# A change to a kernel

A Trainium2 kernel in raw Bass. Each change is traced through the code before it is run; then its result is given, and at the end why.

## The inputs

From the reference program:

~~~python
kernel_name = 'mk_xattn_seq_d1_seqx_r4_17b4b7'
_drawn_inputs = setup_inputs
def setup_inputs(seed: int=0):
    np.random.seed(seed)
    _w = jnp.asarray
    def _rec_inputs():
        import jax
        import jax.numpy as jnp
        _rk = jax.random.key(seed)
        x = -0.000719 + 1.001 * jax.random.normal(jax.random.fold_in(_rk, 1), (8, 512, 320), jnp.float32)
        _lenS = 512 - jax.random.randint(jax.random.fold_in(_rk, 7), (8,), 0, max(1, 512 // 4) + 1, jnp.int32)
        _lenS2 = 512 - jax.random.randint(jax.random.fold_in(_rk, 8), (8,), 0, max(1, 512 // 4) + 1, jnp.int32)
        _ctx_2048P = jax.random.normal(jax.random.fold_in(_rk, 11), (8, 16, 512), jnp.float32)
        _ctx_2048c = jax.random.dirichlet(jax.random.fold_in(_rk, 511), 0.3 * jnp.ones((16,), jnp.float32), (8, 512))
        _ctx_2048t = jnp.einsum('bsk,bkd->bsd', _ctx_2048c, _ctx_2048P)
        _ctx_2048t = _ctx_2048t * jax.lax.rsqrt(jnp.mean(jnp.square(_ctx_2048t)) + 1e-12) * 0.953939
        ctx_2048 = 0.00257118 + 0.99863 * (_ctx_2048t + 0.3 * jax.random.normal(jax.random.fold_in(_rk, 611), (8, 512, 512), jnp.float32))
        fside_S_0 = jax.random.uniform(jax.random.fold_in(_rk, 12), (512,), jnp.float32, 0.0, 0.999706)
        return (x, ctx_2048, fside_S_0)
    x, ctx_2048, fside_S_0 = _rec_inputs()
    def _L0_xattn_setup():
        import jax, jax.numpy as jnp
        import numpy as np
        HEADS = 20
        NUM_TOKENS = 4
        IP_SCALE = 1.0
        SEM_SCALE = 0.5
        RESCALE = 1.0
        EPS = 1e-12
        def _l2norm(x, axis=-1):
            n = jnp.sqrt(jnp.sum(x * x, axis=axis, keepdims=True))
            return x / jnp.maximum(n, EPS)
        key = jax.random.key(seed)
        ks = jax.random.split(key, 10)
        B, S, C = (2, 256, 320)
        T, E = (81, 512)
        inp = {'hidden_states': jax.random.normal(ks[0], (B, S, C), jnp.float32), 'encoder_hidden_states': jax.random.normal(ks[1], (B, T, E), jnp.float32), 'spatial_mask': jax.random.uniform(ks[2], (S,), jnp.float32), 'W_q': jax.random.normal(ks[3], (C, C), jnp.float32) * C ** (-0.5), 'W_k': jax.random.normal(ks[4], (E, C), jnp.float32) * E ** (-0.5), 'W_v': jax.random.normal(ks[5], (E, C), jnp.float32) * E ** (-0.5), 'W_k_ip': jax.random.normal(ks[6], (E, C), jnp.float32) * E ** (-0.5), 'W_v_ip': jax.random.normal(ks[7], (E, C), jnp.float32) * E ** (-0.5), 'W_out': jax.random.normal(ks[8], (C, C), jnp.float32) * C ** (-0.5), 'b_out': jnp.zeros((C,), jnp.float32)}
        return inp
    _L0_xattn_all = _L0_xattn_setup()
    _L0_xattn_in = {k: v for k, v in _L0_xattn_all.items() if k in ('W_q', 'W_k', 'W_v', 'W_k_ip', 'W_v_ip', 'W_out', 'b_out')}
    del _L0_xattn_all
    return {'x': x, 'ctx_2048': ctx_2048, 'fside_S_0': fside_S_0, 'L0_xattn_W_q': _L0_xattn_in['W_q'], 'L0_xattn_W_k': _L0_xattn_in['W_k'], 'L0_xattn_W_v': _L0_xattn_in['W_v'], 'L0_xattn_W_k_ip': _L0_xattn_in['W_k_ip'], 'L0_xattn_W_v_ip': _L0_xattn_in['W_v_ip'], 'L0_xattn_W_out': _L0_xattn_in['W_out'], 'L0_xattn_b_out': _L0_xattn_in['b_out']}
def setup_inputs(seed=0):
    import zlib
    import numpy as np
    out = dict(_drawn_inputs(seed))
    spreads = {'L0_xattn_b_out': (0.0, 0.1)}
    factors = {}
    for name, (base, spread) in spreads.items():
        noise = np.random.default_rng([zlib.crc32(name.encode()), seed]).standard_normal(out[name].shape)
        drawn = base * np.exp(spread * noise) if base else spread * noise
        out[name] = jnp.asarray(drawn.astype(out[name].dtype))
    for name, factor in factors.items():
        out[name] = (out[name] * factor).astype(out[name].dtype)
    return out
~~~

## The kernel

This version passes the check below. Parts that the changes do not touch are left out, as marked.

~~~python
import concourse.bass as bass
from concourse import mybir
from contextlib import ExitStack
def xattn_kernel(
    nc: bass.Bass,
    x: bass.AP,
    ctx: bass.AP,
    spatial_mask: bass.AP,
    w_q: bass.AP,
    w_k: bass.AP,
    w_v: bass.AP,
    w_k_ip: bass.AP,
# ... lines 13 to 16 left out
):
    fp32 = mybir.dt.float32
    fp16 = mybir.dt.float16
# ... lines 20 to 22 left out
    AX = mybir.AxisListType
    B, S, C = x.shape
    E = ctx.shape[2]
    N_IP = 4
    T = ctx.shape[1] - N_IP
# ... lines 28 to 33 left out
    P = 128
    ST = S // P
    TT = 4
    TP = T // TT
    ET = E // P
# ... lines 39 to 42 left out
    PROB_SCALE = 2.0 ** 14
    GRAM_TOP = 2.0 ** 14
    VW_PART = D + N_IP
    VCOLS = 2 * VW_PART + 1
    RCOLS = VW_PART + 1
    U_COLS = [T - TP * k for k in range(TT)]
    GH = [T * k for k in range(TT)]
    UL = [T * TT + sum(U_COLS[:k]) for k in range(TT)]
    U_ALL = T * TT + sum(U_COLS)
    PAIRS = [(0, 0), (1, 0), (2, 0), (0, 1), (1, 1), (0, 2)]
    KS = len(PAIRS) * D
    HEADS = B * H
    UNITS = HEADS * ST
# ... lines 56 to 64 stand in the diff
    u_parts = nc.dram_tensor("u_parts", [B, P, U_ALL], fp16).ap()
    stack = ExitStack()
    with stack:
        def sb(name, shape, dt):
            return stack.enter_context(nc.sbuf_tensor(name, shape, dt))
        def sem(name):
            return stack.enter_context(nc.semaphore(name))
        ident = sb("ident", [P, P], fp32)
        ident16 = sb("ident16", [P, P], fp16)
# ... lines 74 to 77 left out
        wq = sb("wq", [P, 2, NC, C], fp16)
        wkv = sb("wkv", [P, 2 * ET * (2 * C + N_IP)], fp16)
        wk = wkv[:, 0:2 * ET * C].rearrange("p (a e c) -> p a e c", a=2, e=ET)
        wvx = wkv[:, 2 * ET * C:].rearrange("p (a e c) -> p a e c", a=2, e=ET)
# ... lines 82 to 86 left out
        scale = sb("scale", [P, 4], fp32)
        kept_scale = sb("kept_scale", [P, B, 2], fp32)
        reduced = sb("reduced", [P, HEADS, ST, RCOLS], fp32)
        norms = sb("norms", [P, UNITS], fp32)
        x_sb = sb("x_sb", [P, 2, ST, C], fp32)
        u_sb = sb("u_sb", [P, 2, U_ALL], fp16)
        v_ring = sb("v_ring", [P, 2, GROUP, TT, VCOLS], fp16)
        probs = sb("probs", [P, PROB_RING, T], fp32)
        neg_max = sb("neg_max", [P, 4], fp32)
        exp_bias = sb("exp_bias", [P, 4], fp32)
        discard = sb("discard", [P, 2, E], fp32)
        out_raw = sb("out_raw", [P, 4, 2, VCOLS], fp32)
        v_sb = sb("v_sb", [P, H, TT, VCOLS], fp16)
# ... lines 100 to 107 stand in the diff
        q_full = work[:, 0:NC * S].rearrange("p (c s) -> p c s", c=NC)
        resid = work[:, NC * S:2 * NC * S].rearrange("p (r s) -> p r s", r=3)
        sem_parts = sb("sem_parts", [TP, 2, TT, N_IP], fp16)
        gram_hi2 = sb("gram_hi2", [TP, 2, T - TP], fp16)
# ... lines 112 to 128 left out
        ctx_t = carve(P, ET * T).bitcast(fp16).rearrange("p (a e t) -> p a e t", a=2, e=ET)
        x_t = carve(P, NC * S).bitcast(fp16).rearrange("p (a c s) -> p a c s", a=2, c=NC)
        wv_raw = carve(P, ET * C).rearrange("p (e c) -> p e c", e=ET)
        ipn_t = carve(P, ET * ALLIP).bitcast(fp16).rearrange("p (a e i) -> p a e i", a=2, e=ET)
# ... lines 133 to 137 left out
        over_probs = probs[:, :, :].rearrange("p s t -> p (s t)")
        wk_raw = over_probs[:, 0:ET * C].rearrange("p (e c) -> p e c", e=ET)
        wq_raw = over_probs[:, ET * C:(ET + NC) * C].rearrange("p (m c) -> p m c", m=NC)
        w_squares = [late[:, n * ET * C:(n + 1) * ET * C].rearrange("p (e c) -> p e c", c=C) for n in range(3)]
        ip_squares = late[0:ALLIP, 3 * ET * C:3 * ET * C + E]
        NS, U = 2 * ST * C, H * ST
        text = late[:, 0:NS].rearrange("p (a s c) -> p a s c", a=2, s=ST)
        square, root = (late[:, NS + n * UNITS:NS + (n + 1) * UNITS] for n in range(2))
        inv_sum = late[:, NS + 2 * UNITS:NS + 2 * UNITS + 2 * U].rearrange("p (a u) -> p a u", a=2)
# ... lines 147 to 151 left out
        ip_probs_t = sb("ip_probs_t", [96, 2, S], fp32)
        over_u = u_sb[:, :, :].rearrange("p a c -> p (a c)").bitcast(fp32)
        y_sb = over_u[:, 0:ST * C].rearrange("p (s c) -> p s c", s=ST)
        ip_probs = over_u[:, ST * C:ST * C + 2 * ST * HIP].rearrange("p (a s c) -> p a s c", a=2, s=ST)
        bank = [stack.enter_context(nc.psum_tensor(f"bank{j}", [P, 512], fp32)) for j in range(8)]
# ... lines 157 to 164 stand in the diff
        ip_weights_loaded = sem("ip_weights_loaded")
        wq_loaded = sem("wq_loaded")
        wq_padded = sem("wq_padded")
        wk_loaded = sem("wk_loaded")
# ... lines 169 to 208 left out
        values_loaded = [sem(f"values_loaded{n}") for n in range(2)]
        u_loaded = sem("u_loaded")
        flat_padded = sem("flat_padded")
        scores_filled = sem("scores_filled")
# ... lines 213 to 223 stand in the diff
        out_drained = sem("out_drained")
        head_reduced = sem("head_reduced")
        square_ready = sem("square_ready")
        root_ready = sem("root_ready")
# ... lines 228 to 260 left out
        CTX_COL, X_COL, Q_COL, K_COL = range(4)
        V_DOWN, SEM_DOWN = 2.0 ** -16, 2.0 ** -13
        IN_TOP = 2.0 ** 14
        GRAM_SCALE = GRAM_TOP / IN_TOP ** 2
# ... lines 265 to 270 left out
        def apart(eng):
            eng.sem_inc(unwatched, 1)
        def need(eng, signal, count):
            if not isinstance(count, int) or count > 0:
# ... lines 275 to 294 stand in the diff
            for a0, copies in ((0, 3), (3, 2), (5, 1)):
                eng.dma_start(q_ring[a0 * D:(a0 + copies) * D, n], q_parts[b, 0:copies, :, heads, :].rearrange("a d h s -> (a d) h s"))\
                   .then_inc(group_loaded[n], 16)
            for part, (a0, copies) in enumerate(((0, 3), (3, 2), (5, 1))):
                eng.dma_start(k_ring[a0 * D:(a0 + copies) * D, n],
                              k_parts[b, part, :, heads, :].unsqueeze(0).broadcast_to([copies, D, GROUP, T]))\
                   .then_inc(group_loaded[n], 16)
        def load_values(eng, b, i, n):
            eng.dma_start(v_ring[:, n].rearrange("p h k c -> p h (k c)"),
                          v_parts[b, bass.ds(i * GROUP, GROUP), :, :].rearrange("h p c -> p h c")).then_inc(values_loaded[n], 16)
        @block.sync
        def _(sp):
            x_in = x.rearrange("b (s p) c -> b p s c", p=P)
            def load_ctx(b):
                for k in range(TT):
                    sp.dma_start(ctx_sb[:, k, :], ctx[b, k * TP:k * TP + P, :]).then_inc(ctx_loaded, 16)
            sp.dma_start(x_sb[:, 0], x_in[0]).then_inc(x_loaded, 16)
            load_ctx(0)
            for b in range(B):
                sp.dma_start(ip_rows[b * N_IP:(b + 1) * N_IP, 0, :], ctx[b, T:T + N_IP, :]).then_inc(ip_loaded, 16)
            sp.dma_start(wk_ip, w_k_ip.rearrange("(e p) c -> p e c", p=P)).then_inc(ip_weights_loaded, 16)
            sp.dma_start(wv_ip, w_v_ip.rearrange("(e p) c -> p e c", p=P)).then_inc(ip_weights_loaded, 16)
            def store_batch(b):
                for t in range(2 * NC):
                    c0, cn = CT[t % NC]
                    sp.wait_ge(parts_split, R1 + 2 * NC * b + t + 1)
                    dst = (q_parts if t < NC else k_parts)[b].rearrange("a d h s -> (d h) a s")[c0:c0 + cn]
                    n = S if t < NC else T
                    sp.dma_start(dst, parts[0:cn, t, :, 0:n]).then_inc(parts_saved, 16)
                sp.wait_ge(sem_step, 2 * (b + 1))
                sp.dma_start(v_parts[b].rearrange("h p c -> p h c"), v_sb[:, :, :, :].rearrange("p h k c -> p h (k c)"))\
                  .then_inc(v_saved, 16)
                sp.wait_ge(bank_drained[GT_JOB[0]], use(GT_JOB, b))
                sp.wait_ge(bank_drained[G_JOB[-1][0]], use(G_JOB[-1], b))
                sp.dma_start(u_parts[b], u_sb[:, 1, :]).then_inc(u_saved, 16)
            def next_batch(b):
                sp.wait_ge(bank_filled[XT_JOB[-1][0]], use(XT_JOB[-1], b))
                sp.dma_start(x_sb[:, 0], x_in[b + 1]).then_inc(x_loaded, 16)
                sp.wait_ge(bank_filled[CT_JOB[-1][0]], use(CT_JOB[-1], b))
                load_ctx(b + 1)
                store_batch(b)
            sp.wait_ge(row_max_ready, 1)
            next_batch(0)
            with sp.Fori(1, B - 1) as b:
                next_batch(b)
            store_batch(B - 1)
            sp.wait_ge(parts_saved, 1 + 16 * 2 * NC * B)
            sp.wait_ge(v_saved, 1 + 16 * B)
            sp.wait_ge(u_saved, 1 + 16 * B)
            sp.wait_ge(bank_filled[IPS_JOB[0]], use(IPS_JOB, B - 1))
            for n in range(2):
                load_group(sp, 0, n, n)
                load_values(sp, 0, n, n)
            for par in range(2):
# ... lines 349 to 366 stand in the diff
                sp.dma_start(x_sb[:, par], x_in[b]).then_inc(x_reloaded[par], 16)
            out_v = out.rearrange("b (s p) c -> b p s c", p=P)
            def store_y(b):
                for s in range(ST):
                    sp.wait_ge(y_ready, ST * b + s + 1)
                    sp.dma_start(out_v[b, :, s, :], y_sb[:, s, :]).then_inc(y_stored, 16)
            load_x(0, 0)
            load_x(1, 1)
            with sp.Fori(0, B // 2 - 1) as pair:
# ... lines 376 to 380 left out
            sp.wait_ge(y_stored, 16 * ST * B)
        @block.gpsimd
        def _(pool):
            nc.gpsimd.memset(ident[:, :], 0.0).then_inc(consts_made, 1)
# ... lines 385 to 391 left out
            nc.gpsimd.memset(u_sb[:, 1, :], 0.0).then_inc(consts_made, 1)
            nc.gpsimd.memset(spreadmask[:, :, :], 0.0).then_inc(consts_made, 1)
            pool.wait_ge(consts_made, 10)
            nc.gpsimd.affine_select(out=ident[:, :], in_=ident[:, :], compare_op=ALU.not_equal, fill=1.0, base=0,
# ... lines 396 to 419 left out
            def batch(b, first):
                for t in range(2 * NC):
                    cn = CT[t % NC][1]
                    n = S if t < NC else T
                    pool.wait_ge(mid_split, 2 * NC * b + t + 1)
                    nc.gpsimd.tensor_tensor(parts[0:cn, t, 2, 0:n], resid[0:cn, t % R1, 0:n], parts[0:cn, t, 1, 0:n],
                                            ALU.subtract).then_inc(parts_split, 1)
                if first:
# ... lines 428 to 430 left out
                apart(pool)
# ... lines 432 to 435 left out
                apart(pool)
# ... lines 437 to 440 left out
            with pool.Fori(1, B) as b:
                batch(b, False)
            pool.wait_ge(kip_ready, B)
            block_diagonal(vip_bd, vip).then_inc(vip_bd_ready, 1)
# ... lines 445 to 458 stand in the diff
                raw = out_raw[:, 2 * slot:2 * slot + 2].rearrange("p a u c -> p (a u) c")
                nc.gpsimd.tensor_copy(reduced[:, g, :, VW_PART:RCOLS], raw[:, :, VCOLS - 1:VCOLS])
                nc.gpsimd.tensor_tensor(reduced[:, g, :, 0:VW_PART], raw[:, :, 0:VW_PART],
                                        raw[:, :, VW_PART:2 * VW_PART], ALU.add).then_inc(head_reduced, 1)
# ... lines 463 to 479 stand in the diff
            def step(b, par, free):
                if free:
                    pool.wait_ge(text_t_filled, (NC + 1) * (b - 1))
                    apart(pool)
                    apart(pool)
                pool.wait_ge(inv_sum_ready, b + 1)
                apart(pool)
                red_b = reduced[:, bass.ds(b * H, H), :, 0:D]
                inv_b = inv_sum[:, par, :].rearrange("p (h s) -> p h s", s=ST)
                nc.gpsimd.tensor_tensor(text[:, par].rearrange("p s (h d) -> p h s d", d=D), red_b,
                                        inv_b.unsqueeze(3).broadcast_to([P, H, ST, D]), ALU.mult)\
# ... lines 491 to 497 left out
        def _(act):
# ... lines 499 to 507 left out
            def scale_root(b):
                act.wait_ge(top_ready, b + 1)
                nc.scalar.activation(top[:, 1, :], top[:, 0, :], ACT.Sqrt, scale=IN_TOP ** -2).then_inc(top_root_ready, 1)
            act.wait_ge(w_top_ready, 1)
            nc.scalar.activation(w_top[:, 1, :], w_top[:, 0, :], ACT.Sqrt, scale=IN_TOP ** -2).then_inc(w_root_ready, 1)
# ... lines 513 to 517 left out
            def weight_first(w, raw, n):
                nc.scalar.activation(w[:, 0, :, 0:C], raw, ACT.Identity, scale=w_scale[:, n:n + 1]).then_inc(w_hi_split, 1)
            weight_first(wq, wq_raw, 2)
            def ip_tokens():
# ... lines 522 to 525 left out
                nc.scalar.activation(ipn_t[:, 0], bank[1][:, 0:ET * ALLIP].rearrange("p (e i) -> p e i", e=ET),
                                     ACT.Copy, scale=IN_TOP).then_inc(ipn_hi_split, 1)
                act.wait_ge(bank_drained[1], ip_use(1))
            def batch(b, first, last):
                act.wait_ge(bank_drained[SCALE_JOB[0]], use(SCALE_0, 0) if first else use(SCALE_JOB, b - 1))
                apart(act)
                for t in range(IN_TILES):
                    j = (XT_JOB + CT_JOB)[t]
                    act.wait_ge(bank_filled[j[0]], use(j, b))
                    if t < NC:
                        cn = CT[t][1]
                        nc.scalar.activation(x_t[0:cn, 0, t, :], bank[j[0]][0:cn, 0:S], ACT.Identity,
                                             scale=scale[0:cn, X_COL:X_COL + 1]).then_inc(in_hi_split, 1)
                    else:
                        nc.scalar.activation(ctx_t[:, 0, t - NC, :], bank[j[0]][:, 0:T], ACT.Identity,
                                             scale=scale[:, CTX_COL:CTX_COL + 1]).then_inc(in_hi_split, 1)
# ... lines 542 to 550 left out
                def middle(t):
# ... lines 552 to 554 left out
                    nc.scalar.activation(parts[0:cn, t, 1, 0:n], resid[0:cn, t % R1, 0:n], ACT.Copy).then_inc(mid_split, 1)
                act.wait_ge(parts_saved, 1 + 16 * 2 * NC * b)
                for t in range(2 * NC):
                    j, c0, cn = (Q_JOB + K_JOB)[t], *CT[t % NC]
                    act.wait_ge(bank_filled[j[0]], use(j, b))
                    if t < NC:
                        nc.scalar.activation(q_full[0:cn, t, :], bank[j[0]][0:cn, 0:S], ACT.Identity,
                                             scale=scale[0:cn, Q_COL:Q_COL + 1]).then_inc(q_full_ready, 1)
                        nc.scalar.activation(parts[0:cn, t, 0, 0:S], bank[j[0]][0:cn, 0:S], ACT.Identity,
                                             scale=scale[0:cn, Q_COL:Q_COL + 1]).then_inc(hi_split, 1)
                    else:
                        nc.scalar.activation(parts[0:cn, t, 0, 0:T], bank[j[0]][0:cn, 0:T], ACT.Identity,
                                             scale=scale[0:cn, K_COL:K_COL + 1]).then_inc(hi_split, 1)
# ... lines 568 to 573 left out
                for k in range(TT):
# ... lines 575 to 577 left out
                    nc.scalar.activation(v_k[:, :, 0:D], bank[j[0]][0:TP, 0:C].rearrange("p (h d) -> p h d", d=D), ACT.Copy,
                                         scale=V_DOWN)
                    nc.scalar.activation(sem_parts[:, 0, k, :], bank[j[0]][0:TP, C:C + N_IP], ACT.Copy,
                                         scale=SEM_DOWN).then_inc(v_hi_split, 1)
# ... lines 582 to 589 left out
                for k in range(TT):
                    j, n = G_JOB[k], U_COLS[k]
                    act.wait_ge(bank_filled[j[0]], use(j, b))
                    nc.scalar.activation(u_sb[0:TP, 1, GH[k] + k * TP:GH[k] + T], bank[j[0]][0:TP, 0:n], ACT.Copy,
                                         scale=GRAM_SCALE).then_inc(gram_hi_split, 1)
                    if n > TP:
                        if k >= 2:
                            act.wait_ge(bank_drained[G_JOB[k - 2][0]], use(G_JOB[k - 2], b))
                        nc.scalar.activation(gram_hi2[:, k % 2, 0:n - TP], bank[j[0]][0:TP, TP:n], ACT.Copy,
                                             scale=2.0 * GRAM_SCALE).then_inc(gram_hi2_split, 1)
# ... lines 600 to 602 left out
                for k in range(1, TT):
                    src = bank16(GT_JOB[0])[0:TP, GT_COL[k]:GT_COL[k] + k * P].rearrange("p (i t) -> p i t", t=P)[:, :, 0:TP]
                    last_copy = nc.scalar.activation(u_sb[0:TP, 1, GH[k]:GH[k] + k * TP].rearrange("p (i t) -> p i t", t=TP), src, ACT.Copy)
# ... lines 606 to 611 left out
            act.wait_ge(v_saved, 1 + 16 * B)
            act.wait_ge(u_saved, 1 + 16 * B)
            def shift(rnd, j):
                rnd, j = at(rnd, j)
                act.wait_ge(row_max_found, ROUND * rnd + j + 1)
# ... lines 617 to 648 stand in the diff
                    n = j // (ROUND // 2)
                    if j % (ROUND // 2) == LOAD_AT and not (first and n == 0) and not (last and n == 1):
                        free = 1 - n
                        act.wait_ge(scores_filled, ROUND * rnd + n * ROUND // 2)
                        act.wait_ge(unit_done, ROUND * rnd + n * ROUND // 2)
# ... lines 654 to 656 left out
                    if j == 15 and half == 0 and u_par is not None:
                        act.wait_ge(quad_filled, ROUND * rnd)
                        act.dma_start(u_sb[:, u_par, :], u_parts[b + 1]).then_inc(u_loaded, 16)
            units(0, 0, 0, None, True, False)
            units(1, 0, 1, None, False, False)
            with act.Fori(0, B // 2 - 1) as pair:
                for par in range(2):
                    for half in range(2):
                        units(4 * pair + 2 + 2 * par + half, 2 * pair + 1 + par, half, par, False, False)
# ... lines 666 to 671 stand in the diff
            nc.scalar.activation(root, square, ACT.Sqrt).then_inc(root_ready, 1)
            def ip_exps(b):
                act.wait_ge(ip_fused, b + 1)
                nc.scalar.activation(ip_exp, fused, ACT.Exp, scale=SEM_SCALE).then_inc(ip_exp_ready, 1)
            def step(b, par):
                for c, (c0, cn) in enumerate(CT):
                    act.wait_ge(text_t_filled, (NC + 1) * b + c + 1)
                    nc.scalar.activation(text_t[0:cn, par, c, :], bank[c][0:cn, 0:S], ACT.Copy).then_inc(text_t_ready, 1)
                act.wait_ge(text_t_filled, (NC + 1) * b + NC + 1)
                nc.scalar.activation(ip_probs_t[0:HIP, par, :], bank[NC][0:HIP, 0:S], ACT.Copy).then_inc(text_t_ready, 1)
            ip_exps(0)
            for b in range(B):
                act.wait_ge(vw_filled, b + 1)
                nc.scalar.activation(vw[0:HIP, b, :], bank[b][0:HIP, 0:C], ACT.Copy).then_inc(vw_ready, 1)
# ... lines 686 to 693 left out
        def _(dve):
            def squares(b):
                for n_done, k in enumerate([*range(TT, TT + ST), *range(TT)]):
# ... lines 697 to 703 left out
                    nc.vector.scalar_tensor_tensor(discard[0:pn, k % 2, 0:n], a, 1.0, a, ALU.mult, ALU.mult,
                                                   accum_out=sumsq[0:pn, k:k + 1]).then_inc(sumsq_ready, 1)
                dve.wait_ge(sumsq_ready, (TT + ST) * (b + 1))
                nc.vector.tensor_reduce(row_max[0:TP, 0:1], sumsq[0:TP, 0:TT], AX.X, ALU.max)
                nc.vector.tensor_reduce(row_max[:, 1:2], sumsq[:, TT:TT + ST], AX.X, ALU.max).then_inc(row_max_ready, 1)
# ... lines 709 to 722 left out
            def spread_scales(job, job_b, b):
# ... lines 724 to 726 left out
                nc.vector.tensor_copy(scale[:, :], bank[job[0]][:, 0:4]).then_inc(bank_drained[job[0]], 1)
# ... lines 728 to 731 left out
            for n, raw, loaded, count in ((2, wq_raw, wq_loaded, 32), (0, wk_raw, wk_loaded, 16), (1, wv_raw, wv_loaded, 16)):
                dve.wait_ge(loaded, count)
                nc.vector.scalar_tensor_tensor(w_squares[n][:, 0:raw.shape[1], :], raw, 1.0, raw, ALU.mult, ALU.mult,
                                               accum_out=w_sums[:, n:n + 1]).then_inc(w_sums_ready, 1)
            dve.wait_ge(ip_loaded, 16 * B)
            nc.vector.scalar_tensor_tensor(ip_squares, ip_rows[:, 0, :], 1.0, ip_rows[:, 0, :], ALU.mult, ALU.mult,
                                           accum_out=ip_stat[:, 0:1]).then_inc(ip_step, 1)
# ... lines 739 to 746 left out
            nc.vector.tensor_scalar(w_top[:, 2, 0:1], w_top[:, 1, 0:1], SCALE, None, ALU.mult).then_inc(w_row_ready, 1)
            nc.vector.tensor_scalar(w_top[:, 2, 1:2], w_top[:, 1, 1:2], 1.0 / V_DOWN, None, ALU.mult).then_inc(w_row_ready, 1)
# ... lines 749 to 753 left out
            def weight_rest(w, raw, col, nth):
                dve.wait_ge(w_hi_split, nth)
                nc.vector.scalar_tensor_tensor(w[:, 1, :, 0:C], raw, w_scale[:, col:col + 1], w[:, 0, :, 0:C], ALU.mult,
                                               ALU.subtract).then_inc(w_split, 1)
            weight_rest(wq, wq_raw, 2, 1)
            def ip_norms():
# ... lines 760 to 764 left out
                nc.vector.scalar_tensor_tensor(ip_stat[:, 4:5], ip_stat[:, 0:1], ip_stat[:, 3:4], ip_stat[:, 2:3], ALU.mult,
                                               ALU.add).then_inc(ip_step, 1)
                dve.wait_ge(ip_step, 4)
                nc.vector.tensor_scalar(ip_stat[:, 5:6], ip_stat[:, 4:5], 0.5, EPS, ALU.mult, ALU.max).then_inc(ip_step, 1)
# ... lines 769 to 771 left out
                nc.vector.tensor_scalar(ip_rows[:, 1, :], ip_rows[:, 0, :], ip_stat[:, 6:7], None, ALU.mult).then_inc(ip_step, 1)
            def ip_tokens():
                dve.wait_ge(ipn_hi_split, 1)
                nc.vector.scalar_tensor_tensor(ipn_t[:, 1], bank[1][:, 0:ET * ALLIP].rearrange("p (e i) -> p e i", e=ET), IN_TOP,
                                               ipn_t[:, 0], ALU.mult, ALU.subtract).then_inc(bank_drained[1], 1)
# ... lines 777 to 788 left out
            def batch(b, first, last):
                for t in range(IN_TILES):
                    j = (XT_JOB + CT_JOB)[t]
                    dve.wait_ge(in_hi_split, IN_TILES * b + t + 1)
                    if t < NC:
                        cn = CT[t][1]
                        nc.vector.scalar_tensor_tensor(x_t[0:cn, 1, t, :], bank[j[0]][0:cn, 0:S], scale[0:cn, X_COL:X_COL + 1],
                                                       x_t[0:cn, 0, t, :], ALU.mult, ALU.subtract).then_inc(bank_drained[j[0]], 1)
                    else:
                        nc.vector.scalar_tensor_tensor(ctx_t[:, 1, t - NC, :], bank[j[0]][:, 0:T], scale[:, CTX_COL:CTX_COL + 1],
                                                       ctx_t[:, 0, t - NC, :], ALU.mult, ALU.subtract).then_inc(bank_drained[j[0]], 1)
# ... lines 800 to 817 left out
                for k in range(TT):
# ... lines 819 to 824 left out
                    nc.vector.scalar_tensor_tensor(sem_parts[:, 1, k, :], bank[j[0]][0:TP, C:C + N_IP], SEM_DOWN,
                                                   sem_parts[:, 0, k, :], ALU.mult, ALU.subtract).then_inc(bank_drained[j[0]], 1)
                    if k == 1 and not last:
                        squares(b + 1)
                def gram(k):
                    j, n = G_JOB[k], U_COLS[k]
                    full = bank[j[0]]
                    dve.wait_ge(gram_hi_split, TT * b + k + 1)
                    if n > TP:
                        dve.wait_ge(gram_hi2_split, (TT - 1) * b + k + 1)
                        nc.vector.scalar_tensor_tensor(u_sb[0:TP, 1, UL[k] + TP:UL[k] + n], full[0:TP, TP:n], 2.0 * GRAM_SCALE,
                                                       gram_hi2[:, k % 2, 0:n - TP], ALU.mult, ALU.subtract)
                    nc.vector.scalar_tensor_tensor(u_sb[0:TP, 1, UL[k]:UL[k] + TP], full[0:TP, 0:TP], GRAM_SCALE,
                                                   u_sb[0:TP, 1, GH[k] + k * TP:GH[k] + (k + 1) * TP],
                                                   ALU.mult, ALU.subtract).then_inc(bank_drained[j[0]], 1)
# ... lines 840 to 852 left out
                    gram(k)
            batch(0, True, False)
            with dve.Fori(1, B - 1) as b:
                batch(b, False, False)
# ... lines 857 to 892 stand in the diff
            dve.wait_ge(late_loaded, 16 * (1 + B))
            dve.wait_ge(root_ready, 1)
            fused3 = fused.rearrange("p (u n) -> p u n", n=N_IP)
            exp3 = ip_exp.rearrange("p (u n) -> p u n", n=N_IP)
# ... lines 897 to 900 left out
            def elem(b, par, free):
                step = ELEM * b
                done = [0]
                def then(ins):
                    ins.then_inc(elem_step, 1)
                    done[0] += 1
                    dve.wait_ge(elem_step, step + done[0])
                sums = reduced[:, bass.ds(b * H, H), :, RCOLS - 1].rearrange("p h s -> p (h s)")
                if free:
                    dve.wait_ge(text_ready, b - 1)
                    apart(dve)
                then(nc.vector.reciprocal(inv_sum[:, par, :], sums))
                nc.vector.tensor_scalar(inv_sum[:, par, :], inv_sum[:, par, :], kept_scale[:, b, 0:1], None, ALU.mult)\
                  .then_inc(inv_sum_ready, 1)
                guard, inv_guard, ratio, twice, least, norm_b, inv_norm = norm_tmp
                root_b, square_b = root[:, bass.ds(b * U, U)], square[:, bass.ds(b * U, U)]
                then(nc.vector.tensor_scalar(guard, root_b, 1e-18, None, ALU.max))
                then(nc.vector.reciprocal(inv_guard, guard))
                then(nc.vector.tensor_tensor(ratio, square_b, inv_guard, ALU.mult))
                then(nc.vector.tensor_tensor(twice, ratio, guard, ALU.add))
                then(nc.vector.tensor_scalar(least, sums, kept_scale[:, b, 1:2], EPS * SEM_SCALED, ALU.mult, ALU.mult))
# ... lines 922 to 928 left out
                nc.vector.tensor_tensor(fused3, fused3, over_tokens(stat), ALU.subtract).then_inc(ip_fused, 1)
# ... lines 930 to 937 left out
                nc.vector.tensor_tensor(ip_probs[:, par].rearrange("p s (h n) -> p h s n", n=N_IP),
                                        exp3.rearrange("p (h s) n -> p h s n", s=ST),
                                        stat.rearrange("p (h s) -> p h s", s=ST).unsqueeze(3).broadcast_to([P, H, ST, N_IP]),
                                        ALU.mult).then_inc(ip_probs_ready, 1)
# ... lines 942 to 963 left out
        def _(pe):
# ... lines 965 to 1009 left out
            def batch(b, first, last_batch):
# ... lines 1011 to 1097 left out
                for k in range(1, TT):
                    for i in range(k):
                        last = nc.tensor.transpose(bank16(GT_JOB[0])[0:TP, GT_COL[k] + i * P:GT_COL[k] + i * P + TP],
                                                   u_sb[0:TP, 1, GH[i] + k * TP:GH[i] + (k + 1) * TP], ident16[0:TP, 0:TP])
# ... lines 1102 to 1106 left out
            for j in range(8):
                pe.wait_ge(bank_drained[j], end_of_phase1(j))
            def scores(rnd, j):
                rnd, j = at(rnd, j)
# ... lines 1111 to 1146 stand in the diff
            with pe.Fori(0, B // 2 - 1) as pair:
                for par in range(2):
                    pe.wait_ge(u_loaded, 16 * (2 * pair + par + 2))
                    apart(pe)
# ... lines 1151 to 1153 left out
            units(ROUNDS - 2, 1, False)
            units(ROUNDS - 1, 1, True)
            pe.wait_ge(wout_loaded, 32)
            pe.wait_ge(vip_bd_ready, 1)
            for b in range(B):
                if b == Y_BANK:
                    pe.wait_ge(norms_done, UNITS)
# ... lines 1161 to 1165 left out
            def text_transposes(b, par, free):
# ... lines 1167 to 1169 left out
                for c, (c0, cn) in enumerate(CT):
                    for s in range(ST):
                        last = nc.tensor.transpose(bank[c][0:cn, s * P:(s + 1) * P], text[:, par, s, c0:c0 + cn], ident[:, :])
# ... lines 1173 to 1218 left out
~~~

## The check

Each version is built for the chip and then run in the instruction-level simulator with its race detector on. The run must end, and the outputs must be finite and agree with the reference within bounds. A version can fail by a data race, a semaphore race, a deadlock, NaN or inf, wrong values, a read of memory that it has not written, or a refusal by the build. The simulator fills memory that was never written with NaN and refuses most reads of bytes that still belong to an earlier tile. The race detector takes semaphore waits and drains, with what follows from them, as order. Queue order serves between TensorE's matmuls and transposes, except in the row-tile case below; on another engine it does not order a compute instruction's write after an earlier compute instruction's read, whatever the distance. It also counts as data races, when nothing orders them, two engines on one PSUM bank and 32-partition quadrant, reads included; two matmuls from different row tiles of one tiling mode into one bank and quadrant; and two Pool instructions in which different Q7 cores both read or both write the same 16 partitions, the cores being counted from each operand's start partition. A wait on an engine's compute instruction covers its earlier compute instructions. Most reads of SBUF or PSUM bytes last written under another tensor's name are refused, padding included.

## Change 1, to the kernel above

~~~diff
--- before.py
+++ after.py
@@ -56,9 +56,9 @@
     GROUP = 5
     ROUND = 2 * GROUP * ST
     ROUNDS = UNITS // ROUND
-    LEAD = 6
-    PROB_RING, FLAT_RING, TURNED_RING = 10, 4, 8
-    POOL_LO = (0, 2, 4, 6)
+    LEAD, T_LEAD = 8, 3
+    PROB_RING, RING = 10, 4
+    PAIRS_PER_ROUND = ROUND // 2
     q_parts = nc.dram_tensor("q_parts", [B, 3, D, H, S], bf16).ap()
     k_parts = nc.dram_tensor("k_parts", [B, 3, D, H, T], bf16).ap()
     v_parts = nc.dram_tensor("v_parts", [B, H, P, TT * VCOLS], fp16).ap()
@@ -100,8 +100,12 @@
         work = sb("work", [P, 2 * NC * S], fp32)
         late = sb("late", [P, 2 * NC * 3 * S // 2], fp32)
         parts = late[:, :].bitcast(bf16).rearrange("p (t a s) -> p t a s", t=2 * NC, a=3)
-        turned = late[:, 0:TURNED_RING * 2 * TT * P // 2].bitcast(fp16).rearrange("p (r a k s) -> p r a k s", r=TURNED_RING, a=2, k=TT)
-        flat = wkv[:, 0:FLAT_RING * 2 * TT * P].rearrange("p (r a k t) -> p r a k t", r=FLAT_RING, a=2, k=TT)
+        late16 = late[:, :].bitcast(fp16)
+        t_end = RING * 2 * TT * P
+        turned = late16[:, 0:t_end].rearrange("p (r a k s) -> p r a k s", r=RING, a=2, k=TT)
+        probs_hi, probs_lo = (late16[0:TP, t_end + n * 2 * S:t_end + (n + 1) * 2 * S].rearrange("p (r s) -> p r s", r=2) for n in range(2))
+        half_hi = late16[:, t_end + 4 * S:t_end + 4 * S + RING * T].rearrange("p (r t) -> p r t", r=RING)
+        flat = wkv[:, 0:RING * 2 * TT * P].rearrange("p (r a k t) -> p r a k t", r=RING, a=2, k=TT)
         q_ring = work[0:KS, 0:2 * GROUP * S // 2].bitcast(bf16).rearrange("p (n h s) -> p n h s", n=2, h=GROUP)
         k_ring = x_sb[0:KS, :, :, :].rearrange("p r s c -> p (r s c)")[:, 0:2 * GROUP * T // 2].bitcast(bf16)\
             .rearrange("p (n h t) -> p n h t", n=2, h=GROUP)
@@ -157,8 +161,7 @@
         def bank16(j):
             return bank[j][:, :].bitcast(fp16)
         GT_COL = [0, 0, P, 3 * P]
-        S_BANK, Y_BANK, O_BANK = 0, 2, 6
-        S_BANKS, Y_BANKS = 2, 4
+        S_BANK, PT_BANK, Y_BANK, O_BANK = 0, 2, 4, 6
         consts_made = sem("consts_made")
         unwatched = sem("unwatched")
         ip_loaded = sem("ip_loaded")
@@ -213,11 +216,15 @@
         row_max_found = sem("row_max_found")
         bias_ready = sem("bias_ready")
         probs_ready = sem("probs_ready")
+        flat_hi_ready = sem("flat_hi_ready")
+        flat_lo_ready = sem("flat_lo_ready")
+        turned_landed = [sem(f"turned_landed{r}") for r in range(RING)]
+        half_ready = sem("half_ready")
+        probs_t_filled = sem("probs_t_filled")
         hi_ready = sem("hi_ready")
-        dve_lo_ready = sem("dve_lo_ready")
-        pool_lo_ready = sem("pool_lo_ready")
-        turned_landed = [sem(f"turned_landed{r}") for r in range(TURNED_RING)]
-        weight_ready = sem("weight_ready")
+        lo_ready = sem("lo_ready")
+        odd_weight_ready = sem("odd_weight_ready")
+        even_weight_ready = sem("even_weight_ready")
         quad_filled = sem("quad_filled")
         unit_done = sem("unit_done")
         norms_done = sem("norms_done")
@@ -275,20 +282,15 @@
                 eng.wait_ge(signal, count)
         def at(rnd, j):
             return rnd + j // ROUND, j % ROUND
-        def by_pool(j):
-            return j % 8 in POOL_LO
-        POOL_LOS = [sum(by_pool(i) for i in range(j)) for j in range(ROUND + 1)]
-        def lo_made(eng, rnd, j):
+        def nth(rnd, j):
             rnd, j = at(rnd, j)
-            if by_pool(j):
-                need(eng, pool_lo_ready, POOL_LOS[ROUND] * rnd + POOL_LOS[j] + 1)
-            else:
-                need(eng, dve_lo_ready, (ROUND - POOL_LOS[ROUND]) * rnd + j - POOL_LOS[j] + 1)
+            return PAIRS_PER_ROUND * rnd + j // 2
         def landed(eng, rnd, j):
             rnd, j = at(rnd, j)
-            need(eng, turned_landed[j % TURNED_RING], 16 * (ROUND // TURNED_RING * rnd + j // TURNED_RING + 1))
+            r = j // 2 % RING
+            need(eng, turned_landed[r], 16 * (PAIRS_PER_ROUND // RING * rnd + j // 2 // RING + 1))
         def flat_rows(j):
-            return flat[:, j % FLAT_RING]
+            return flat[:, j // 2 % RING]
         block = stack.enter_context(nc.Block())
         def load_group(eng, b, i, n):
             heads = bass.ds(i * GROUP, GROUP)
@@ -349,18 +351,17 @@
                 sp.dma_start(u_sb[:, par, :], u_parts[par]).then_inc(u_loaded, 16)
             sp.wait_ge(flat_padded, 1)
             def turn(rnd, j):
-                sp.wait_ge(hi_ready, ROUND * rnd + j + 1)
+                sp.wait_ge(flat_lo_ready, nth(rnd, j) + 1)
                 apart(sp)
-                lo_made(sp, rnd, j)
+                need(sp, unit_done, ROUND * rnd + j + 1 - 2 * RING)
                 apart(sp)
-                need(sp, unit_done, ROUND * rnd + j + 1 - TURNED_RING)
-                apart(sp)
-                sp.dma_start_transpose(turned[:, j % TURNED_RING].rearrange("p a k s -> p (a k) s"),
-                                       flat_rows(j).rearrange("p a k t -> p (a k t)")).then_inc(turned_landed[j % TURNED_RING], 16)
-            for j in range(ROUND):
+                r = j // 2 % RING
+                sp.dma_start_transpose(turned[:, r].rearrange("p a k s -> p (a k) s"),
+                                       flat[:, r].rearrange("p a k t -> p (a k t)")).then_inc(turned_landed[r], 16)
+            for j in range(1, ROUND, 2):
                 turn(0, j)
             with sp.Fori(1, ROUNDS) as rnd:
-                for j in range(ROUND):
+                for j in range(1, ROUND, 2):
                     turn(rnd, j)
             sp.wait_ge(scores_filled, UNITS)
             def load_x(b, par):
@@ -445,14 +446,19 @@
             pool.wait_ge(scores_filled, 1)
             nc.gpsimd.memset(flat[:, :, :, :, TP:P], 0.0).then_inc(flat_padded, 1)
             def remainder(rnd, j):
-                pool.wait_ge(hi_ready, ROUND * rnd + j + 1)
+                pool.wait_ge(flat_hi_ready, nth(rnd, j) + 1)
                 rows = flat_rows(j)
                 nc.gpsimd.tensor_tensor(rows[:, 1, :, 0:TP], probs[:, j % PROB_RING, :].rearrange("p (k t) -> p k t", k=TT),
-                                        rows[:, 0, :, 0:TP], ALU.subtract).then_inc(pool_lo_ready, 1)
-            def weigh(rnd, j):
-                lo_made(pool, rnd, j)
+                                        rows[:, 0, :, 0:TP], ALU.subtract).then_inc(flat_lo_ready, 1)
+            def weigh_odd(rnd, j):
+                pool.wait_ge(flat_lo_ready, nth(rnd, j) + 1)
                 own = probs[:, at(rnd, j)[1] % PROB_RING, :].rearrange("p (k t) -> p k t", k=TT)
-                nc.gpsimd.tensor_tensor(own, own, flat_rows(j)[:, 1, :, 0:TP], ALU.add).then_inc(weight_ready, 1)
+                nc.gpsimd.tensor_tensor(own, own, flat_rows(at(rnd, j)[1])[:, 1, :, 0:TP], ALU.add).then_inc(odd_weight_ready, 1)
+            def weigh_even(rnd, j):
+                pool.wait_ge(half_ready, nth(rnd, j) + 1)
+                pool.wait_ge(probs_t_filled, nth(rnd, j) + 1)
+                own = probs[:, at(rnd, j)[1] % PROB_RING, :]
+                nc.gpsimd.tensor_tensor(own, own, half_hi[:, at(rnd, j)[1] // 2 % RING, :], ALU.subtract).then_inc(even_weight_ready, 1)
             def reduce_head(g, slot):
                 pool.wait_ge(out_drained, 2 * g + 2)
                 apart(pool)
@@ -463,17 +469,20 @@
             REDUCE_AT = LEAD + 1 + ST - 1
             def units(rnd, first):
                 for j in range(ROUND):
-                    if by_pool(j):
+                    if j % 2 == 1:
                         remainder(rnd, j)
-                    if not (first and j < 2):
-                        weigh(rnd, j - 2)
+                        if not (first and j < 2):
+                            weigh_odd(rnd, j - 2)
+                    elif not (first and j < 6):
+                        weigh_even(rnd, j - 6)
                     if j % ST == REDUCE_AT % ST and not (first and j < REDUCE_AT):
                         reduce_head(ROUND // ST * rnd + (j - REDUCE_AT) // ST, (j - REDUCE_AT) // ST % 2)
             units(0, True)
             with pool.Fori(1, ROUNDS) as rnd:
                 units(rnd, False)
-            weigh(ROUNDS, -2)
-            weigh(ROUNDS, -1)
+            weigh_odd(ROUNDS, -1)
+            for j in (-6, -4, -2):
+                weigh_even(ROUNDS, j)
             for g in range(HEADS - 1 - (REDUCE_AT - ST) // ST, HEADS):
                 reduce_head(g, g % 2)
             pool.wait_ge(head_reduced, HEADS)
@@ -617,32 +626,50 @@
                 nc.scalar.activation(exp_bias[:, j % 4:j % 4 + 1], neg_max[:, j % 4:j % 4 + 1], ACT.Copy, bias=LOG_SCALE)\
                   .then_inc(bias_ready, 1)
             def exp(rnd, j):
-                act.wait_ge(bias_ready, ROUND * rnd + j + 1)
+                if j % 2 == 1:
+                    act.wait_ge(bias_ready, nth(rnd, j) + 1)
+                else:
+                    act.wait_ge(row_max_found, ROUND * rnd + j + 1)
                 need(act, norms_done, ROUND * rnd + j + 1 - PROB_RING)
-                nc.scalar.activation(probs[:, j % PROB_RING, :], bank[S_BANK + j % S_BANKS][:, 0:T], ACT.Exp,
-                                     bias=exp_bias[:, j % 4:j % 4 + 1]).then_inc(probs_ready, 1)
-            def hi(rnd, j, first):
+                bias = exp_bias if j % 2 == 1 else neg_max
+                nc.scalar.activation(probs[:, j % PROB_RING, :], bank[S_BANK + j % 2][:, 0:T], ACT.Exp,
+                                     bias=bias[:, j % 4:j % 4 + 1]).then_inc(probs_ready, 1)
+            def flat_hi(rnd, j, first):
                 act.wait_ge(probs_ready, ROUND * rnd + j + 1)
-                if not (first and j < FLAT_RING):
-                    landed(act, rnd, j - FLAT_RING)
-                    need(act, weight_ready, ROUND * rnd + j + 1 - FLAT_RING)
+                if not (first and j < 2 * RING):
+                    landed(act, rnd, j - 2 * RING)
+                    need(act, odd_weight_ready, nth(rnd, j) + 1 - RING)
                 nc.scalar.activation(flat_rows(j)[:, 0, :, 0:TP], probs[:, j % PROB_RING, :].rearrange("p (k t) -> p k t", k=TT),
-                                     ACT.Copy).then_inc(hi_ready, 1)
+                                     ACT.Copy).then_inc(flat_hi_ready, 1)
+            def halve(rnd, j):
+                act.wait_ge(probs_ready, ROUND * rnd + j + 1)
+                need(act, even_weight_ready, nth(rnd, j) + 1 - RING)
+                nc.scalar.activation(half_hi[:, j // 2 % RING, :], probs[:, j % PROB_RING, :], ACT.Copy, scale=0.5)\
+                  .then_inc(half_ready, 1)
+            def hi(rnd, j):
+                act.wait_ge(probs_t_filled, nth(rnd, j) + 1)
+                rnd, j = at(rnd, j)
+                need(act, unit_done, ROUND * rnd + j - 3)
+                r = j // 2 % 2
+                nc.scalar.activation(probs_hi[:, r, :], bank[PT_BANK + r][0:TP, 0:S], ACT.Copy, scale=PROB_SCALE)\
+                  .then_inc(hi_ready, 1)
             def drain_out(g, pair, slot):
                 act.wait_ge(unit_done, ST * g + 2 * pair + 2)
                 need(act, head_reduced, g - 1)
                 nc.scalar.activation(out_raw[:, 2 * slot + pair].rearrange("p u c -> p (u c)"),
                                      bank[O_BANK + pair][:, 0:2 * VCOLS], ACT.Copy).then_inc(out_drained, 1)
             DRAIN_AT = LEAD
-            LOAD_AT = 9
+            LOAD_AT, HI_AT = 9, 5
             def units(rnd, b, half, u_par, first, last):
                 for j in range(ROUND):
-                    if first and j == 0:
-                        shift(0, 0)
+                    if j % 2 == 1 and not (first and j < HI_AT):
+                        hi(rnd, j - HI_AT)
                     exp(rnd, j)
-                    if not (last and j == ROUND - 1):
+                    if j % 2 == 0:
                         shift(rnd, j + 1)
-                    hi(rnd, j, first)
+                        halve(rnd, j)
+                    else:
+                        flat_hi(rnd, j, first)
                     if j % 2 == (DRAIN_AT + 1) % 2 and not (first and j < DRAIN_AT + 1):
                         g, st = (j - DRAIN_AT) // ST, (j - DRAIN_AT) % ST
                         drain_out(ROUND // ST * rnd + g, st // 2, g % 2)
@@ -666,6 +693,8 @@
             units(ROUNDS - 2, B - 1, 0, None, False, False)
             units(ROUNDS - 1, B - 1, 1, None, False, True)
             for u in range(UNITS - DRAIN_AT, UNITS):
+                if u % 2 == 0 and u >= UNITS - HI_AT + 1:
+                    hi(ROUNDS, u - UNITS)
                 if u % 2 == 1:
                     drain_out(u // ST, u % ST // 2, u // ST % 2)
             act.wait_ge(square_ready, 1)
@@ -857,36 +886,37 @@
             batch(B - 1, False, True)
             def row_maximum(rnd, j):
                 dve.wait_ge(scores_filled, ROUND * rnd + j + 1)
-                need(dve, bias_ready, ROUND * rnd + j - 3)
-                nc.vector.tensor_reduce(neg_max[:, j % 4:j % 4 + 1], bank[S_BANK + j % S_BANKS][:, 0:T], AX.X, ALU.max, negate=True)\
+                need(dve, probs_ready, ROUND * rnd + j - 3)
+                nc.vector.tensor_reduce(neg_max[:, j % 4:j % 4 + 1], bank[S_BANK + j % 2][:, 0:T], AX.X, ALU.max, negate=True)\
                   .then_inc(row_max_found, 1)
             def norm(rnd, j):
+                dve.wait_ge(odd_weight_ready if j % 2 == 1 else even_weight_ready, nth(rnd, j) + 1)
                 rnd, j = at(rnd, j)
                 v = ROUND * rnd + j
                 dve.wait_ge(quad_filled, v + 1)
-                dve.wait_ge(weight_ready, v + 1)
                 own = probs[:, j % PROB_RING, :]
-                nc.vector.scalar_tensor_tensor(own, bank[Y_BANK + j % Y_BANKS][:, 0:T], 1.0, own, ALU.mult, ALU.mult,
-                                               accum_out=norms[:, bass.ds(v, 1)]).then_inc(norms_done, 1)
+                nc.vector.scalar_tensor_tensor(own, bank[Y_BANK + j % 2][:, 0:T], 1.0 if j % 2 == 1 else 2.0 * PROB_SCALE, own,
+                                               ALU.mult, ALU.mult, accum_out=norms[:, bass.ds(v, 1)]).then_inc(norms_done, 1)
             def lo(rnd, j):
-                rnd, j = at(rnd, j)
-                dve.wait_ge(hi_ready, ROUND * rnd + j + 1)
-                rows = flat_rows(j)
-                nc.vector.tensor_tensor(rows[:, 1, :, 0:TP], probs[:, j % PROB_RING, :].rearrange("p (k t) -> p k t", k=TT),
-                                        rows[:, 0, :, 0:TP], ALU.subtract).then_inc(dve_lo_ready, 1)
+                dve.wait_ge(hi_ready, nth(rnd, j) + 1)
+                r = at(rnd, j)[1] // 2 % 2
+                nc.vector.scalar_tensor_tensor(probs_lo[:, r, :], bank[PT_BANK + r][0:TP, 0:S], PROB_SCALE, probs_hi[:, r, :],
+                                               ALU.mult, ALU.subtract).then_inc(lo_ready, 1)
+            LO_AT = 6
             def units(rnd, first):
                 for j in range(ROUND):
                     row_maximum(rnd, j)
                     if not (first and j < LEAD + 1):
                         norm(rnd, j - LEAD - 1)
-                    if not (first and j == 0) and not by_pool((j - 1) % ROUND):
-                        lo(rnd, j - 1)
+                    if j % 2 == 0 and not (first and j < LO_AT):
+                        lo(rnd, j - LO_AT)
             units(0, True)
             with dve.Fori(1, ROUNDS) as rnd:
                 units(rnd, False)
-            lo(ROUNDS, -1)
-            for j in range(-LEAD - 1, 0):
-                norm(ROUNDS, j)
+            for j in range(LEAD + 1):
+                norm(ROUNDS, j - LEAD - 1)
+                if j % 2 == 0 and j < LO_AT:
+                    lo(ROUNDS, j - LO_AT)
             dve.wait_ge(head_reduced, HEADS)
             dve.wait_ge(norms_done, UNITS)
             nc.vector.tensor_scalar(square, norms[:, :], 0.0, SQUARE_SCALE, ALU.max, ALU.mult).then_inc(square_ready, 1)
@@ -1111,36 +1141,53 @@
                 n, h, st = j // (GROUP * ST), j // ST % GROUP, j % ST
                 if j % (GROUP * ST) == 0:
                     pe.wait_ge(group_loaded[n], 16 * 6 * (rnd + 1))
-                need(pe, probs_ready, ROUND * rnd + j + 1 - S_BANKS)
-                nc.tensor.matmul(bank[S_BANK + j % S_BANKS][:, 0:T], q_ring[:, n, h, st * P:(st + 1) * P], k_ring[:, n, h, :],
+                need(pe, probs_ready, ROUND * rnd + j - 1)
+                nc.tensor.matmul(bank[S_BANK + j % 2][:, 0:T], q_ring[:, n, h, st * P:(st + 1) * P], k_ring[:, n, h, :],
                                  start=True, stop=True).then_inc(scores_filled, 1)
-            def unit(rnd, j, par, ahead):
+            def transposes(rnd, j):
+                rnd, j = at(rnd, j)
+                pe.wait_ge(probs_ready, ROUND * rnd + j + 1)
+                need(pe, lo_ready, nth(rnd, j) - 1)
+                for k in range(TT):
+                    last = nc.tensor.transpose(bank[PT_BANK + j // 2 % 2][0:TP, k * P:(k + 1) * P],
+                                               probs[:, j % PROB_RING, k * TP:(k + 1) * TP], ident[:, :])
+                last.then_inc(probs_t_filled, 1)
+            def unit(rnd, j, par, last):
                 n, h, st = j // (GROUP * ST), j // ST % GROUP, j % ST
-                y, o = bank[Y_BANK + j % Y_BANKS][:, 0:T], bank[O_BANK + st // 2][:, (st % 2) * VCOLS:(st % 2 + 1) * VCOLS]
-                both = turned[0:TP, j % TURNED_RING]
-                if ahead:
+                y, o = bank[Y_BANK + st % 2][:, 0:T], bank[O_BANK + st // 2][:, (st % 2) * VCOLS:(st % 2 + 1) * VCOLS]
+                if not (last and j + LEAD >= ROUND):
                     scores(rnd, j + LEAD)
+                if (j + T_LEAD) % 2 == 0 and not (last and j + T_LEAD >= ROUND):
+                    transposes(rnd, j + T_LEAD)
                 if j % (GROUP * ST) == 0:
                     pe.wait_ge(values_loaded[n], 16 * (rnd + 1))
-                landed(pe, rnd, j)
-                need(pe, norms_done, ROUND * rnd + j + 1 - Y_BANKS)
+                if j % 2 == 1:
+                    landed(pe, rnd, j)
+                    both = [turned[0:TP, j // 2 % RING, a] for a in range(2)]
+                else:
+                    pe.wait_ge(lo_ready, nth(rnd, j) + 1)
+                    both = [a[:, j // 2 % 2, :].rearrange("p (k s) -> p k s", k=TT) for a in (probs_hi, probs_lo)]
+                need(pe, norms_done, ROUND * rnd + j - 1)
                 if st % 2 == 0:
                     need(pe, out_drained, ROUND // 2 * rnd + j // 2 - 1)
                 for k in range(TT):
-                    hi_k = both[:, 0, k, :]
+                    hi_k = both[0][:, k, :]
                     nc.tensor.matmul(o, hi_k, v_ring[0:TP, n, h, k, :], start=(k == 0), stop=False)
                     nc.tensor.matmul(y, hi_k, u_sb[0:TP, par, GH[k]:GH[k] + T], start=(k == 0), stop=False)
-                    last = nc.tensor.matmul(y[:, k * TP:T], hi_k, u_sb[0:TP, par, UL[k]:UL[k] + U_COLS[k]], start=False,
+                    done = nc.tensor.matmul(y[:, k * TP:T], hi_k, u_sb[0:TP, par, UL[k]:UL[k] + U_COLS[k]], start=False,
                                             stop=(k == TT - 1))
-                last.then_inc(quad_filled, 1)
+                done.then_inc(quad_filled, 1)
                 for k in range(TT):
-                    last = nc.tensor.matmul(o, both[:, 1, k, :], v_ring[0:TP, n, h, k, :], start=False, stop=(k == TT - 1))
-                last.then_inc(unit_done, 1)
+                    done = nc.tensor.matmul(o, both[1][:, k, :], v_ring[0:TP, n, h, k, :], start=False, stop=(k == TT - 1))
+                done.then_inc(unit_done, 1)
             def units(rnd, par, last):
                 for j in range(ROUND):
-                    unit(rnd, j, par, not last or j + LEAD < ROUND)
+                    unit(rnd, j, par, last)
             for j in range(LEAD):
                 scores(0, j)
+                t = j - LEAD + T_LEAD
+                if t >= 0 and t % 2 == 0:
+                    transposes(0, t)
             pe.wait_ge(u_loaded, 32)
             units(0, 0, False)
             units(1, 0, False)
~~~

### Trace

1. Hunks in order.
- Constants: `LEAD, T_LEAD = 8, 3`, `RING = 4`, `PAIRS_PER_ROUND` = 20. ROUND = 40, ROUNDS = 16, UNITS = 640, T = 508, TP = 127.
- `late` re-cut: `turned` (4 slots), `probs_hi`, `probs_lo`, `half_hi`; `flat` ring of 4 on `wkv`.
- Banks: S 0-1, PT 2-3 (new), Y 4-5 (was 2-5), O 6-7.
- Semaphores: eleven removed, eleven added.
- Helpers: `nth`, `landed`, `flat_rows`.
- Sync: `turn` for odd units only. Pool: `remainder`, `weigh_odd`, `weigh_even`.
- ACT: `exp`, `flat_hi`, `halve`, `hi`, tail. DVE: `row_maximum`, `norm`, `lo`, tail. PE: `scores`, `transposes`, `unit`, prologue.

2. Space in `late`: 2·3·3·256 = 4608 fp32 = 9216 fp16. `turned` takes 4·2·4·128 = 4096; `probs_hi` 4096-5120; `probs_lo` 5120-6144; `half_hi` 6144-8176. There is no overlap, and the end lies under the old `turned` end of 8192. `flat` is 4096 of the 5152 columns of `wkv`, as before.

3. ACT and DVE now write `late` in this phase. Can that hit the stores still reading `parts`? Sync waits `parts_saved, 1 + 16 * 2 * NC * B` before `load_group`; PE waits `group_loaded`; ACT waits `row_max_found` and so on to `probs_ready`. `halve`, `hi` and `lo` all follow that chain. At the end `square` (fp16 5120-6400) covers `probs_lo` and `half_hi`. DVE waits `head_reduced, HEADS` and `norms_done, UNITS` first, which imply every unit's matmuls and every `weigh_even`. Closed.

4. Scores and maxima. `scores(u)` waits probs_ready u-1, so exp(u-2) has left bank u%2. exp even waits `row_max_found`; exp odd waits `bias_ready` nth+1, and `shift` now runs only for odd units, so the counts agree (unit 1: count 1; unit 39: 20). `neg_max` slot u%4 was read by exp(u-4) if even and by shift(u-4) if odd; DVE waits probs_ready u-3, covering both. `exp_bias` slot reuse by ACT itself is ordered through row_max_found(u), whose DVE instruction waited for exp(u-4).

5. `probs` ring of 10: exp(u) waits norms_done u-9, that is norm(u-10). For an even unit the readers are the transposes, `halve` and `weigh_even`; `weigh_even` waits both `half_ready` and `probs_t_filled`, and norm waits `even_weight_ready`. For an odd unit flat_hi, remainder, weigh_odd and norm form a chain. The in-place writes are therefore ordered after all reads.

6. Odd path. Unit 9: slot 4//1%4 = 0, shared with unit 1. flat_hi(9) waits landed(1) = 16 and odd_weight_ready 4+1-4 = 1. remainder(9) follows flat_hi(9). turn(9) waits unit_done 9+1-8 = 2, so unit 1 has read `turned[0]` before the overwrite, and no two transfers share a semaphore in flight. Unit 47 (round 1, j = 7): slot 3, count 16·(5+0+1) = 96, the sixth use after units 7, 15, 23, 31, 39. Agrees.

7. Even path. Unit 4 (pair 2): PT bank 2. Transposes wait lo_ready 2-1 = 1, so lo(0) has read the bank, after hi(0). hi(4) waits unit_done 1, so unit 0 has read both `probs_hi` and `probs_lo` slot 0; lo(4) follows hi(4). ACT and DVE never read the PT bank together, since `lo` waits `hi_ready`. `half_hi` slot: halve(8) waits even_weight_ready 4+1-4 = 1. Forty and twenty are even, so parity survives round ends; for the 4-slot rings, 20/4 = 5 is whole.

8. Legality. Each transpose reads [128,127] fp32 with fp32 `ident` and writes [127,128] fp32 into its bank, four filling 512 columns. The DVE `lo` has one PSUM input and one SBUF input. Pool touches only SBUF, and every operand starts at partition 0. Rows 0-126 and all 512 columns are written before `hi` reads. `turned` partition 127 is not read, and flat padding is memset before `turn` through `flat_padded`.

9. Arithmetic. Even probs are unscaled p; hi = fp16(2^14·p), lo = 2^14·p − hi. The weight is p − fp16(p/2), about (hi + 2lo)/2^15, and norm multiplies by 2·2^14. The result y·(hi+2lo) matches the odd form y·(p+lo), assuming LOG_SCALE is ln(2^14), a definition left out. For p below about 2^-13 the half goes subnormal, an absolute error near 2^-26 beside a maximum of 1: negligible. Does the sum column scale alike? Both parities feed 2^14·p to `o`.

10. Y and O. `y` uses st%2 = j%2; PE waits norms_done u-1, so norm(u-2) left the bank. O: `out_drained` of pair−1 is unchanged and DRAIN_AT = 8 follows LEAD. PE writes to S, PT, Y and O are in order on TensorE.

11. Start deadlock? Prologue: scores(5) needs exp(3), then transposes(0). ACT at j = 5 does hi(0) before exp(5); transposes(0) need only exp(0). scores(6) needs exp(4); scores(7) needs exp(5), then transposes(2), which hi(2) at j = 7 wants. shift(7) at j = 6 needs scores(7), which needs exp(5). DVE lo(0) at iteration 6 follows row_maximum(6). It flows.

12. Middle trip, PE unit u. scores(u+8) needs exp(u+6). That needs row_max(u+6) (scores issued at unit u-2), norm(u-4) (DVE iteration u+5), and ACT's earlier hi(u) or hi(u+1), whose transposes came at unit u-3 or u-2 with unit_done up to u-3. Pool's weigh_even(u-4) runs at iteration u+2, behind flat_hi(u+1) at most. lo(u) at DVE iteration u+6 comes after norm(u-3). norm(u-2) at iteration u+7 needs scores(u+7), already issued, and its weight from Pool iteration u+4. Nothing depends on unit u itself.

13. Group loads: ACT at j = 9 waits unit_done 40·rnd, ten units behind; j = 29 likewise. PE wants that group first at unit 12 or 32. Closed.

14. Tail. ACT loop ends with hi(634) and drain 631; then drains 633, 635, hi(636), drain 637, hi(638), drain 639. Drain 635 needs unit 635, which needs transposes(638) (lo(634), DVE tail j = 0) and norm(633) (j = 2, before lo(636)). Drain 637 needs unit 637: norm(635) precedes lo(638) at j = 4. It also needs head 157 reduced; Pool does that after weigh_even(638), which needs only transposes(638), issued in unit 635. Reduced heads: the loop ends at (636−12)/4 = 156, the tail range starts at 160−1−2 = 157. Norms: the loop ends at 630, the tail covers 631-639. No cycle.

15. `if b == Y_BANK` now waits at b = 4, so vw matmuls reach PT banks 2 and 3 without the norms wait. Is a reader left there? PE waited lo_ready for units 636 and 638, and each lo follows its hi, so both readers are done. Banks 0-1: landed(639) implies exp(639). Banks 4-5 have the norms wait. The lines for the O banks are left out; they are not in the diff.

16. Weighing: every ring closes with a matching count and no cycle turned up. The riskiest new access is the reuse of `probs_hi`/`probs_lo` with PT banks 2-3, closed by `need(act, unit_done, ROUND * rnd + j - 3)` and `need(pe, lo_ready, nth(rnd, j) - 1)`. The forecast is a pass, with residual doubt in the left-out lines.

Verdict before the run: it passes the check (chance of passing: 87 in 100).

### Result

The version passed the check. It also gave the right result on a Trainium2 chip.

## Why change 1 passed

A near version deadlocked:

~~~text
DeadlockException: Deadlock detected!
simulate(): machine quiescent with 37 timeline(s) still parked — deadlock:
  core 0 I-1832: parked on SemWait { wait: SyncWait { sync_type: semaphore, id: 178, ant_name: Some("probs_t_filled"), wait_mode: sem_ge_imm, wait_value: Some(1), wait_reg: None }, receive_overhead_ns: 8 }
  core 0 I-252: parked on SemWait { wait: SyncWait { sync_type: semaphore, id: 172, ant_name: Some("flat_lo_ready"), wait_mode: sem_ge_imm, wait_value: Some(3), wait_reg: None }, receive_overhead_ns: 0 }
[cut]
~~~

From that version to this one:

~~~diff
--- before.py
+++ after.py
@@ -1186,6 +1186,7 @@
             for j in range(LEAD):
                 scores(0, j)
-            for j in range(0, T_LEAD, 2):
-                transposes(0, j)
+                t = j - LEAD + T_LEAD
+                if t >= 0 and t % 2 == 0:
+                    transposes(0, t)
             pe.wait_ge(u_loaded, 32)
             units(0, 0, False)
~~~

The place most easily broken is the start on TensorE, before `units(0, 0, False)`. At j = 5 ACT runs `hi(0)` before `exp(5)`, and `hi` begins with `act.wait_ge(probs_t_filled, nth(rnd, j) + 1)`, here 1. In the prologue `scores(7)` needs `probs_ready` 6, which only `exp(5)` supplies. So the transposes of unit 0 must be queued ahead of `scores(7)`. With `t = j - LEAD + T_LEAD` they come at j = 5, right after `scores(5)`. They need only `exp(0)`, and `need(pe, lo_ready, nth(rnd, j) - 1)` asks for nothing there. Unit 2's transposes follow `scores(7)`, and `hi(2)` wants them at ACT's j = 7, after `exp(5)`.

The near version queued all eight `scores` ahead of any `transposes`. ACT then waits for `probs_t_filled` 1, the first parked wait in the message. TensorE likely waits at `scores(7)` for `probs_ready` 6; that line is cut. `flat_hi(5)` never runs, so the `turn` of unit 5 likely gives the parked `flat_lo_ready` 3.

The deciding rule is program order: each engine takes its instructions in written order, and by the code these two waits form a cycle. The message shows the cycle's effect. The steady loop keeps the same order by calling `transposes` three units ahead inside `unit`.

The trace in hindsight. The forecast was right. Step 11 decided it: it placed transposes(0) after `scores(5)` and before the wait of `scores(7)` on `exp(5)`, the order the near version lacked. Step 16 ranked the ring reuse as riskiest, though the near run broke in the prologue.

Step 9, "near 2^-26", is low: fp16 subnormals are 2^-24 apart, so rounding can err by up to 2^-25; still negligible. Step 14, "needs only transposes(638)", is false: `weigh_even` also waits for `half_ready`, supplied by `halve` of unit 638 inside ACT's last loop, so no cycle follows.

Step 9 assumed the definition of LOG_SCALE, and step 15 left the O banks to unprinted lines. The simulator pass settles both for the check; the separate chip run gave the right result.

To carry over. When a change adds a stage that one engine feeds and another waits for inside a software pipeline, walk the prologue too: the stage's first instances must be queued before any prologue instruction whose wait depends on the consumer getting past them.
